# Cross-engine waits and Pool ordering in a raw-Bass graph layer: constant setup, projection banks, score-phase hand-over and staging of z blocks

A Trainium2 kernel in raw Bass, reviewed for correctness before it was run.

## The reference

~~~python
import numpy as np
import jax
import jax.numpy as jnp
def _softmax(x, axis=-1):
    return jax.nn.softmax(x, axis=axis)
def _gelu(x):
    return jax.nn.gelu(x, approximate=True)
def _silu(x):
    return jax.nn.silu(x)
def _sigmoid(x):
    return jax.nn.sigmoid(x)
def _layernorm(x, axis=-1, eps=1e-05):
    m = jnp.mean(x, axis=axis, keepdims=True)
    v = jnp.var(x, axis=axis, keepdims=True)
    return (x - m) / jnp.sqrt(v + eps)
def _scatter_add(tgt, idx, src, axis=0):
    return tgt.at[idx].add(src)
def _segment_sum(src, seg, n):
    return jax.ops.segment_sum(src, seg, n)
kernel_name = 'mk_adj_resnorm_d1_adj_r2_369131'
def setup_inputs(seed: int=0):
    np.random.seed(seed)
    _w = jnp.asarray
    def _rec_inputs():
        import jax
        import jax.numpy as jnp
        _gk = jax.random.key(seed)
        x = -9.806e-05 + 1 * jax.random.normal(jax.random.fold_in(_gk, 1), (8192, 128), jnp.float32)
        _a = jax.random.bernoulli(jax.random.fold_in(_gk, 2), 0.00195312, (8192, 8192))
        _a = jnp.logical_or(_a, jnp.swapaxes(_a, -1, -2))
        _a = jnp.logical_or(_a, jnp.eye(8192, dtype=bool))
        _af = _a.astype(jnp.float32)
        _af = _af * jax.random.uniform(jax.random.fold_in(_gk, 3), (8192, 8192), jnp.float32, 0.05, 1)
        adj = _af
        return (x, adj)
    x, adj = _rec_inputs()
    def _L0_gnn_setup():
        import jax, jax.numpy as jnp
        import numpy as np
        def _lap_mul(A, x):
            d = 1.0 / jnp.sqrt(jnp.sum(A, axis=-1))
            return d[:, None] * (A @ (d[:, None] * x))
        key = jax.random.key(seed)
        k1, k2, k3, k4, k5, k6 = jax.random.split(key, 6)
        N, D_IN, D_OUT = (2048, 128, 128)
        x = jax.random.normal(k1, (N, D_IN), dtype=jnp.float32)
        A = jax.random.uniform(k2, (N, N), dtype=jnp.float32)
        s1 = 1.0 / np.sqrt(D_IN)
        W1 = jax.random.uniform(k3, (D_IN, D_OUT), minval=-s1, maxval=s1, dtype=jnp.float32)
        b1 = jax.random.uniform(k4, (D_OUT,), minval=-s1, maxval=s1, dtype=jnp.float32)
        W2 = jax.random.uniform(k5, (D_IN, D_OUT), minval=-s1, maxval=s1, dtype=jnp.float32)
        b2 = jax.random.uniform(k6, (D_OUT,), minval=-s1, maxval=s1, dtype=jnp.float32)
        return {'x': x, 'A': A, 'W1': W1, 'b1': b1, 'W2': W2, 'b2': b2, 'sigma': 1, 'k': 4}
    _L0_gnn_all = _L0_gnn_setup()
    _L0_gnn_in = {k: v for k, v in _L0_gnn_all.items() if k in ('W1', 'b1', 'W2', 'b2')}
    del _L0_gnn_all
    return {'x': x, 'adj': adj, 'L0_gnn_W1': _L0_gnn_in['W1'], 'L0_gnn_b1': _L0_gnn_in['b1'], 'L0_gnn_W2': _L0_gnn_in['W2'], 'L0_gnn_b2': _L0_gnn_in['b2']}
def reference(x, adj, L0_gnn_W1, L0_gnn_b1, L0_gnn_W2, L0_gnn_b2):
    import jax
    import jax.numpy as jnp
    def _L0_gnn_ref(x, A, W1, b1, W2, b2, sigma, k):
        import jax, jax.numpy as jnp
        import numpy as np
        def _lap_mul(A, x):
            d = 1.0 / jnp.sqrt(jnp.sum(A, axis=-1))
            return d[:, None] * (A @ (d[:, None] * x))
        z = _lap_mul(A, x) @ W1 + b1
        z = jax.nn.leaky_relu(z, negative_slope=0.1)
        sq = jnp.sum(z * z, axis=-1)
        d2 = sq[:, None] + sq[None, :] - 2.0 * (z @ z.T)
        d2 = jnp.maximum(d2, 0.0)
        S = jnp.sqrt(d2 + 1e-10)
        S = jnp.exp(-S / (2.0 * sigma))
        order = jnp.argsort(-S, axis=-1)
        ranks = jnp.argsort(order, axis=-1)
        S = jnp.where(ranks < k, S, 0.0)
        A2 = S + A
        out = _lap_mul(A2, x) @ W2 + b2
        return out
    x = _layernorm(x + _L0_gnn_ref(x, adj, L0_gnn_W1, L0_gnn_b1, L0_gnn_W2, L0_gnn_b2, 1, 4), axis=-1)
    return x
_drawn_inputs = setup_inputs
def setup_inputs(seed=0):
    import zlib
    import numpy as np
    out = dict(_drawn_inputs(seed))
    spreads = {}
    factors = {}
    for name, (base, spread) in spreads.items():
        noise = np.random.default_rng([zlib.crc32(name.encode()), seed]).standard_normal(out[name].shape)
        drawn = base * np.exp(spread * noise) if base else spread * noise
        out[name] = jnp.asarray(drawn.astype(out[name].dtype))
    for name, factor in factors.items():
        out[name] = (out[name] * factor).astype(out[name].dtype)
    return out
~~~

## The kernel before

This version failed with a data race:

~~~text
RaceCondition: Serialization hazard (Pool instruction with Q7 core 4 writing SBUF partitions 64-79 then Pool instruction with Q7 core 0 writing SBUF partitions 64-79): the earlier instruction is Pool instruction #10 and engine Pool is only synchronized with Pool instructions through #8 when the current instruction issues; two Q7 cores both reading, or both writing, the same 16 SBUF partitions at the same time can corrupt data and hang the Pool engine (seen on trn2 hardware). Make the Pool engine wait for the earlier instruction's completion before it issues the current one.
Earlier instruction:
I-4820 :  PL TensorScalarAffineSelect out=[dt.float32@ident_set:[[128, 128], [1, 128]]] in=[R[Pool_val_1065353216_4821], dt.float32@ident_set:[[128, 128], [1, 128]]] base=0 pattern=[[-1, 128]] channel_multiplier=1 compare_op=AluOpType.not_equal fill_value=nan  update:S[neg_step]++1
Current instruction:
I-4824 :  PL Memset out=[dt.bfloat16@negsel_set+8192:[[128, 1], [1, 128]]] mode=Const constant=49024  update:S[neg_step]++1
~~~

~~~python
from contextlib import ExitStack
import concourse.bass as bass
from concourse import mybir
P = 128
N = 8192
D = 128
NB = N // P
SB = 1024
NS = N // SB
BS = SB // P
CH = 512
HB = BS // 2
RING = 3
TOPK = 4
EPS_D2 = 1e-10
EPS_LN = 1e-5
ALU = mybir.AluOpType
ACT = mybir.ActivationFunctionType
AX = mybir.AxisListType
F32 = mybir.dt.float32
BF16 = mybir.dt.bfloat16
U32 = mybir.dt.uint32
TILES_A = NS * NS
TILES_B = NS * (NS - 1) // 2
C0 = TILES_A + TILES_B
QB = NS * (NS + 1) // 2
QC = QB + TILES_B
def gnn_kernel(nc, at, xt, x, w1, b1, w2, b2, out, q_dram):
    with ExitStack() as ctx:
        def sb(name, shape, dt=F32):
            return ctx.enter_context(nc.sbuf_tensor(name, shape, dt))
        def sem(name):
            return ctx.enter_context(nc.semaphore(name))
        ring = sb("ring", [P, RING, BS, SB])
        Y = sb("Y", [P, NB, D])
        U = sb("U", [P, N])
        sqp = sb("sqp", [P, N], BF16)
        ystage = sb("ystage", [P, 2, HB, D])
        ptmp = sb("ptmp", [P, 2, CH])
        part = sb("part", [P, SB])
        rsum = sb("rsum", [P, SB])
        diag = sb("diag", [P, BS, P])
        ztmp = sb("ztmp", [P, CH])
        xts = sb("xts", [P, 2, CH])
        ident = sb("ident", [P, P])
        ones = sb("ones", [P, P])
        negsel = sb("negsel", [P, P], BF16)
        w2s = sb("w2s", [P, D])
        b1s = sb("b1s", [P, 1])
        b2b = sb("b2b", [P, 1, D])
        rn = sb("rn", [P, NB])
        dn = sb("dn", [P, NB])
        sqn = sb("sqn", [P, NB])
        d2n = sb("d2n", [P, NB])
        mhalf = sb("mhalf", [P, NB])
        top8 = sb("top8", [P, 2, 8])
        idx8 = sb("idx8", [P, 2, 8], U32)
        gidx = sb("gidx", [P, 2, TOPK], U32)
        stat = sb("stat", [P, 4, BS])
        w1s = diag[:, 0, :]
        b2r = diag[0:1, 1, :]
        zsq, resid = part, rsum
        rows = [ring[:, q, :, :].rearrange("p b i -> p (b i)") for q in range(2)]
        zst = rsum[:, 0:2 * P].rearrange("p (q i) -> p q i", q=2)
        topv = part[:, 0:NB * TOPK].rearrange("p (b k) -> p b k", k=TOPK)
        S = part[:, NB * TOPK:2 * NB * TOPK].rearrange("p (b k) -> p b k", k=TOPK)
        topi = part[:, 2 * NB * TOPK:3 * NB * TOPK].bitcast(U32).rearrange("p (b k) -> p b k", k=TOPK)
        acc, gsum, xin, obuf, osq, gath = (U[:, t * SB:(t + 1) * SB] for t in range(6))
        gsum, xin, obuf, osq = (v.rearrange("p (b d) -> p b d", b=BS) for v in (gsum, xin, obuf, osq))
        G = gath.rearrange("p (q k d) -> p q k d", q=2, k=TOPK)
        ps = ctx.enter_context(nc.psum_tensor("ps", [P, 8, CH], F32))
        PROD, BC, SQ, SMALL = 0, 2, 4, 6
        half_sem = [sem(f"half_sem{s}") for s in range(2 * RING)]
        half_loaded = sem("half_loaded")
        consts_in = sem("consts_in")
        const_step = sem("const_step")
        neg_step = sem("neg_step")
        xt_sem = [sem(f"xt_sem{q}") for q in range(2)]
        proj_done = sem("proj_done")
        proj_used = sem("proj_used")
        staged = [sem(f"staged{h}") for h in range(2)]
        w0_used = sem("w0_used")
        chunk_done = [sem(f"chunk_done{c}") for c in range(2)]
        evicted = [sem(f"evicted{c}") for c in range(2)]
        added = [sem(f"added{c}") for c in range(2)]
        part_done = sem("part_done")
        row_step = sem("row_step")
        rnat_done = sem("rnat_done")
        rn_copied = sem("rn_copied")
        d_ready = sem("d_ready")
        y_ready = sem("y_ready")
        u_done = sem("u_done")
        diag_ready = sem("diag_ready")
        bc_done = sem("bc_done")
        z_step = sem("z_step")
        zsq_ready = sem("zsq_ready")
        sq_done = sem("sq_done")
        sqn_copied = sem("sqn_copied")
        split_step = sem("split_step")
        z_staged = sem("z_staged")
        scores_done = sem("scores_done")
        banks_free = sem("banks_free")
        max_done = sem("max_done")
        row_free = sem("row_free")
        top_kept = sem("top_kept")
        dist_step = sem("dist_step")
        root_done = sem("root_done")
        s_ready = sem("s_ready")
        deg_step = sem("deg_step")
        d2_ready = sem("d2_ready")
        q_ready = sem("q_ready")
        q_stored = sem("q_stored")
        gidx_ready = sem("gidx_ready")
        g_sem = [sem(f"g_sem{q}") for q in range(2)]
        g_step = sem("g_step")
        turned = sem("turned")
        x_loaded = sem("x_loaded")
        ln_step = sem("ln_step")
        rstd_ready = sem("rstd_ready")
        out_stored = sem("out_stored")
        Z_OPS, SPLIT_OPS, LN_OPS = 6, 5, 11
        def products_before(n):
            if n >= TILES_A:
                return QB + n - TILES_A
            i, r = divmod(n, NS)
            return i * (i + 1) // 2 + max(0, r - (NS - 1 - i))
        def over(column, n):
            return column.rearrange("p (b a) -> p b a", a=1).to_broadcast([P, BS, n])
        x_rows = x.rearrange("(i b p) d -> i p b d", b=BS, p=P)
        out_rows = out.rearrange("(i b p) d -> i p b d", b=BS, p=P)
        block = ctx.enter_context(nc.Block())
        @block.sync
        def _(sp):
            for dst, src in ((w1s, w1), (w2s[:, :], w2), (b1s[:, :], b1), (b2r, b2)):
                sp.dma_start(dst, src).then_inc(consts_in, 16)
            def pass_on(slot, h, turn):
                sp.wait_ge(half_sem[2 * slot + h], turn * 16 + 16)
                sp.sem_inc(half_loaded, 1)
            tiles = [(i, r) for i in range(NS) for r in range(NS)]
            tiles += [(NS - 1 - m, r) for m in range(1, NS) for r in range(m)]
            for n, (i, r) in enumerate(tiles):
                slot = n % RING
                if n >= RING:
                    sp.wait_ge(part_done, min(n - RING + 1, TILES_A))
                    if products_before(n - RING + 1):
                        sp.wait_ge(chunk_done[1], products_before(n - RING + 1))
                for h in range(2):
                    sp.dma_start(ring[:, slot, h * HB:(h + 1) * HB, :],
                                 at[i * NS + r, :, h * HB:(h + 1) * HB, :]).then_inc(half_sem[2 * slot + h], 16)
                    if n:
                        pass_on((n - 1) % RING, h, (n - 1) // RING)
            for h in range(2):
                pass_on((C0 - 1) % RING, h, (C0 - 1) // RING)
            def tile_c(c, t, g):
                slot, before = (C0 + t) % RING, (C0 + t - 1) % RING
                sp.wait_ge(chunk_done[1], c + (QC - RING + 1))
                for h in range(2):
                    sp.dma_start(ring[:, slot, h * HB:(h + 1) * HB, :],
                                 at[c, :, h * HB:(h + 1) * HB, :]).then_inc(half_sem[2 * slot + h], 16)
                    if not (isinstance(c, int) and c == 0):
                        pass_on(before, h, g + (C0 + t - 1) // RING)
            tile_c(0, 0, 0)
            sp.wait_ge(row_free, 2 + NB)
            tile_c(1, 1, 0)
            tile_c(2, 2, 0)
            with sp.Fori(1, NS * NS // RING) as g:
                for t in range(RING):
                    tile_c(g * RING + t, t, g)
            tile_c(NS * NS - 1, 0, NS * NS // RING)
            for h in range(2):
                pass_on((C0 + NS * NS - 1) % RING, h, (C0 + NS * NS - 1) // RING)
        @block.tensor
        def _(pe):
            def project(s0, w):
                with pe.Fori(0, NB // (2 * HB)) as g:
                    for q in range(2):
                        pe.wait_ge(xt_sem[q], g * 16 + (s0 // 2 * 16 + 16))
                        if s0 + q:
                            pe.wait_ge(proj_used, g * 2 + (s0 + q))
                        for b in range(HB):
                            mm = pe.matmul(ps[:, BC + q, b * D:(b + 1) * D], xts[:, q, b * P:(b + 1) * P],
                                           w, start=True, stop=True)
                        mm.then_inc(proj_done, 1)
            def product(q, n):
                for c in range(2):
                    if not (isinstance(q, int) and q == 0):
                        pe.wait_ge(evicted[c], q)
                    for b in range(BS):
                        if c == 0 and b % HB == 0:
                            pe.wait_ge(half_loaded, n * 2 + (1 + b // HB))
                            pe.wait_ge(staged[b // HB], q + 1)
                        mm = pe.matmul(ps[:, PROD + c, :], ystage[:, b // HB, b % HB, :],
                                       ring[:, n % RING, b, c * CH:(c + 1) * CH],
                                       start=(b == 0), stop=(b == BS - 1))
                        if c == 1 and b == HB - 1:
                            mm.then_inc(w0_used, 1)
                    mm.then_inc(chunk_done[c], 1)
            def spread_d(f):
                pe.wait_ge(diag_ready, f + 1)
                if f:
                    pe.wait_ge(z_step, Z_OPS * f)
                for c in range(2):
                    mm = pe.matmul(ps[:, BC + c, :], ones[:, :],
                                   diag[:, c * HB:(c + 1) * HB, :].rearrange("p b i -> p (b i)"),
                                   start=True, stop=True)
                mm.then_inc(bc_done, 1)
            def squares(f):
                pe.wait_ge(zsq_ready, f + 1)
                if f:
                    pe.wait_ge(split_step, SPLIT_OPS * f)
                    pe.wait_ge(sqn_copied, f)
                for c in range(2):
                    pe.matmul(ps[:, SQ + c, :], ones[:, :], zsq[:, c * CH:(c + 1) * CH], start=True, stop=True)
                for b in range(BS):
                    mm = pe.matmul(ps[:, SMALL, b:b + 1], zsq[:, b * P:(b + 1) * P], ones[:, 0:1],
                                   start=True, stop=True)
                mm.then_inc(sq_done, 1)
            pe.wait_ge(const_step, 2)
            pe.wait_ge(consts_in, 64)
            pe.matmul(ps[:, SMALL, 0:D], ones[0:1, :], b2r, start=True, stop=True).then_inc(proj_done, 1)
            project(0, w1s)
            pe.wait_ge(proj_used, 1)
            for i in range(NS):
                q0 = i * (i + 1) // 2
                if i:
                    with pe.Fori(0, i) as k:
                        product(k + q0, k + (NS * i + NS - 1 - i))
                pe.wait_ge(row_step, NS * (i + 1))
                if i:
                    pe.wait_ge(rn_copied, i)
                for b in range(BS):
                    mm = pe.matmul(ps[:, SMALL, b:b + 1], rsum[:, b * P:(b + 1) * P], ones[:, 0:1],
                                   start=True, stop=True)
                mm.then_inc(rnat_done, 1)
                product(q0 + i, NS * i + NS - 1)
            pe.wait_ge(proj_used, 1 + NB // HB)
            spread_d(0)
            pe.wait_ge(rn_copied, NS)
            for m in range(1, NS):
                q0 = QB + m * (m - 1) // 2
                with pe.Fori(0, m) as k:
                    product(k + q0, k + (q0 - QB + TILES_A))
                squares(m - 1)
                spread_d(m)
            pe.wait_ge(z_step, Z_OPS * NS - 1)
            project(NB // HB, w2s[:, :])
            squares(NS - 1)
            pe.wait_ge(split_step, SPLIT_OPS * NS)
            with pe.Fori(0, NB // 2) as g:
                for q in range(2):
                    pe.wait_ge(z_staged, g * 2 + (q + 1))
                    for cc in range(NS):
                        pair = 2 * (cc % 2)
                        pe.wait_ge(banks_free, g * (2 * NS) + (NS * q + cc + 1))
                        for c in range(2):
                            cols = slice((2 * cc + c) * CH, (2 * cc + c + 1) * CH)
                            pe.matmul(ps[:, pair + c, :], zst[:, q, :], U[:, cols], start=True, stop=False)
                            mm = pe.matmul(ps[:, pair + c, :], negsel[:, :], sqp[:, cols], start=False, stop=True)
                        mm.then_inc(scores_done, 1)
            pe.wait_ge(banks_free, 2 + NS * NB)
            with pe.Fori(0, NS) as i:
                with pe.Fori(0, NS) as r:
                    product(i * NS + r + QC, i * NS + r + C0)
                for c in range(2):
                    pe.wait_ge(added[c], i * NS + (QC + NS))
                pe.wait_ge(ln_step, i * LN_OPS)
                for b in range(BS):
                    mm = pe.transpose(ps[:, BC + b // HB, (b % HB) * P:(b % HB + 1) * P],
                                      acc[:, b * P:(b + 1) * P], ident[:, :])
                mm.then_inc(turned, 1)
        @block.scalar
        def _(act):
            def load_xt(s, q):
                act.dma_start(xts[:, q, :], xt[:, bass.ds(s * CH, CH)]).then_inc(xt_sem[q], 16)
            def keep_projection(s, q):
                act.wait_ge(proj_done, s + 2)
                act.activation(Y[:, bass.ds((s % (NB // HB)) * HB, HB), :].rearrange("p b d -> p (b d)"),
                               ps[:, BC + q, :], ACT.Copy).then_inc(proj_used, 1)
            def stage(q, j, h):
                if not (isinstance(q, int) and q == 0):
                    act.wait_ge(chunk_done[1] if h else w0_used, q)
                act.activation(ystage[:, h, :, :], Y[:, bass.ds(j * BS + h * HB, HB), :],
                               ACT.Copy).then_inc(staged[h], 1)
            def evict(q, c):
                act.wait_ge(chunk_done[c], q + 1)
                if not (isinstance(q, int) and q == 0):
                    act.wait_ge(added[c], q)
                act.activation(ptmp[:, c, :], ps[:, PROD + c, :], ACT.Copy).then_inc(evicted[c], 1)
            def step(q, j):
                for h in range(2):
                    evict(q - 1, h)
                    stage(q, j, h)
            def first(q, j):
                for h in range(2):
                    stage(q, j, h)
            def flush(q):
                for c in range(2):
                    evict(q, c)
            load_xt(0, 0)
            load_xt(1, 1)
            act.wait_ge(proj_done, 1)
            act.activation(b2b[:, 0, :], ps[:, SMALL, 0:D], ACT.Copy).then_inc(proj_used, 1)
            with act.Fori(0, NB // HB // 2) as g:
                for q in range(2):
                    keep_projection(g * 2 + q, q)
                    load_xt((g * 2 + (q + 2)) % (NB // HB), q)
            for i in range(NS):
                q0 = i * (i + 1) // 2
                if i:
                    first(q0, 0)
                if i > 1:
                    with act.Fori(1, i) as k:
                        step(k + q0, k)
                act.wait_ge(rnat_done, i + 1)
                act.activation(rn[:, i * BS:(i + 1) * BS], ps[:, SMALL, 0:BS], ACT.Copy).then_inc(rn_copied, 1)
                if i:
                    flush(q0 + i - 1)
                act.wait_ge(y_ready, i + 1)
                first(q0 + i, i)
                flush(q0 + i)
            def square(f):
                act.wait_ge(z_step, Z_OPS * (f + 1))
                if f:
                    act.wait_ge(sq_done, f)
                act.activation(zsq[:, :], U[:, (NS - 1 - f) * SB:(NS - f) * SB],
                               ACT.Square).then_inc(zsq_ready, 1)
            def keep_squares(f):
                act.wait_ge(sq_done, f + 1)
                act.activation(sqn[:, (NS - 1 - f) * BS:(NS - f) * BS], ps[:, SMALL, 0:BS],
                               ACT.Copy).then_inc(sqn_copied, 1)
            act.wait_ge(row_step, NS * NS)
            for m in range(1, NS):
                q0 = QB + m * (m - 1) // 2
                first(q0, NS - m)
                square(m - 1)
                if m > 1:
                    with act.Fori(1, m) as k:
                        step(k + q0, k + (NS - m))
                flush(q0 + m - 1)
                keep_squares(m - 1)
            for h in range(2):
                act.wait_ge(staged[h], QC)
            square(NS - 1)
            with act.Fori(0, NB // HB // 2 - 1) as g:
                for q in range(2):
                    keep_projection(g * 2 + (q + NB // HB), q)
                    load_xt(g * 2 + (q + 2), q)
            for q in range(2):
                keep_projection(2 * NB // HB - 2 + q, q)
            keep_squares(NS - 1)
            act.wait_ge(split_step, SPLIT_OPS * NS)
            act.sem_inc(banks_free, 2)
            with act.Fori(0, NB // 2) as g:
                for q in range(2):
                    act.wait_ge(row_free, g * 2 + (q + 1))
                    for cc in range(NS):
                        act.wait_ge(scores_done, g * (2 * NS) + (NS * q + cc + 1))
                        act.activation(rows[q][:, cc * SB:(cc + 1) * SB],
                                       ps[:, 2 * (cc % 2):2 * (cc % 2) + 2, :].rearrange("p c i -> p (c i)"),
                                       ACT.Copy).then_inc(banks_free, 1)
            act.wait_ge(dist_step, 2)
            act.activation(S, topv, ACT.Sqrt).then_inc(root_done, 1)
            act.wait_ge(root_done, 1)
            act.activation(S, S, ACT.Exp, scale=-0.5).then_inc(s_ready, 1)
            for j in range(NS):
                act.wait_ge(q_ready, j + 1)
                act.dma_start(q_dram[j * SB:(j + 1) * SB, :].rearrange("(b p) d -> p b d", p=P),
                              Y[:, j * BS:(j + 1) * BS, :]).then_inc(q_stored, 16)
            with act.Fori(0, NS) as i:
                first(i * NS + QC, (i + 1) % NS)
                with act.Fori(1, NS) as r:
                    step(i * NS + r + QC, (i + 1 + r) % NS)
                flush(i * NS + (QC + NS - 1))
            act.wait_ge(q_stored, 16 * NS)
        @block.vector
        def _(dve):
            with dve.Fori(0, NS) as i:
                for first in (True, False):
                    def sum_tile(n):
                        dve.wait_ge(half_loaded, n * 2 + 2)
                        dve.wait_ge(row_step, n)
                        dve.tensor_reduce(part[:, :], ring[:, n % RING, :, :].rearrange("p b i -> p i b"),
                                          AX.X, ALU.add).then_inc(part_done, 1)
                        dve.wait_ge(part_done, n + 1)
                    if first:
                        sum_tile(i * NS)
                        dve.wait_ge(rnat_done, i)
                        dve.tensor_copy(rsum[:, :], part[:, :]).then_inc(row_step, 1)
                    else:
                        with dve.Fori(1, NS) as r:
                            sum_tile(i * NS + r)
                            dve.tensor_tensor(rsum[:, :], rsum[:, :], part[:, :], ALU.add).then_inc(row_step, 1)
            dve.wait_ge(rnat_done, NS)
            with dve.Fori(0, NS) as f:
                sup = (f * (NS - 1) + (NS - 1)) % NS
                dve.wait_ge(bc_done, f + 1)
                dve.wait_ge(u_done, f + 1)
                for c in range(2):
                    u = U[:, bass.ds(sup * SB + c * CH, CH)]
                    dve.wait_ge(z_step, f * Z_OPS + 3 * c)
                    dve.tensor_tensor(ztmp[:, :], u, ps[:, BC + c, :], ALU.mult).then_inc(z_step, 1)
                    dve.wait_ge(z_step, f * Z_OPS + (3 * c + 1))
                    dve.tensor_scalar(ztmp[:, :], ztmp[:, :], b1s[:, :], None, ALU.add).then_inc(z_step, 1)
                    dve.wait_ge(z_step, f * Z_OPS + (3 * c + 2))
                    dve.scalar_tensor_tensor(out=u, in0=ztmp[:, :], scalar=0.1, in1=ztmp[:, :],
                                             op0=ALU.mult, op1=ALU.max).then_inc(z_step, 1)
                dve.wait_ge(sq_done, f + 1)
                sq = ps[:, SQ:SQ + 2, :].rearrange("p c i -> p (c i)")
                cols = bass.ds(sup * SB, SB)
                dve.tensor_copy(sqp[:, cols], sq).then_inc(split_step, 1)
                for t, p0 in enumerate((64, 96)):
                    dve.wait_ge(split_step, f * SPLIT_OPS + (2 * t + 1))
                    dve.tensor_tensor(resid[p0:P, :], sq[p0:P, :] if t == 0 else resid[p0:P, :],
                                      sqp[p0:P, cols], ALU.subtract).then_inc(split_step, 1)
                    dve.wait_ge(split_step, f * SPLIT_OPS + (2 * t + 2))
                    dve.tensor_copy(sqp[p0:P, cols], resid[p0:P, :]).then_inc(split_step, 1)
            dve.wait_ge(sq_done, NS)
            dve.sem_inc(row_free, 2)
            with dve.Fori(0, NB // 2) as g:
                for q in range(2):
                    dve.wait_ge(banks_free, g * (2 * NS) + (NS * (q + 1) + 2))
                    dve.wait_ge(top_kept, g * 4 + 2 * q)
                    dve.max(top8[:, q, :], rows[q]).then_inc(max_done, 1)
                    dve.wait_ge(max_done, g * 2 + (q + 1))
                    dve.max_index(idx8[:, q, :], top8[:, q, :], rows[q]).then_inc(row_free, 1)
                    dve.tensor_copy(topv[:, bass.ds(g * 2 + q, 1), :], top8[:, q:q + 1, 0:TOPK]).then_inc(top_kept, 1)
                    dve.wait_ge(row_free, g * 2 + (q + 3))
                    dve.tensor_copy(topi[:, bass.ds(g * 2 + q, 1), :], idx8[:, q:q + 1, 0:TOPK]).then_inc(top_kept, 1)
            dve.wait_ge(top_kept, 2 * NB)
            dve.wait_ge(sqn_copied, NS)
            dve.tensor_tensor(topv, sqn.rearrange("p (b a) -> p b a", a=1).to_broadcast([P, NB, TOPK]), topv,
                              ALU.subtract).then_inc(dist_step, 1)
            dve.wait_ge(dist_step, 1)
            dve.tensor_scalar(topv, topv, 0.0, EPS_D2, ALU.max, ALU.add).then_inc(dist_step, 1)
            dve.wait_ge(s_ready, 1)
            dve.tensor_reduce(d2n[:, :], S, AX.X, ALU.add).then_inc(deg_step, 1)
            dve.wait_ge(deg_step, 1)
            dve.tensor_tensor(d2n[:, :], d2n[:, :], rn[:, :], ALU.add).then_inc(deg_step, 1)
            dve.wait_ge(d2_ready, 1)
            dve.wait_ge(proj_used, 1 + 2 * NB // HB)
            for j in range(NS):
                yj = Y[:, j * BS:(j + 1) * BS, :]
                dve.tensor_tensor(yj, yj, over(d2n[:, j * BS:(j + 1) * BS], D), ALU.mult).then_inc(q_ready, 1)
            dve.tensor_copy(gidx[:, 0, :], topi[:, 0, :]).then_inc(gidx_ready, 1)
            with dve.Fori(0, NS) as i:
                with dve.Fori(0, BS // 2) as rr:
                    for t in range(2):
                        blk = i * BS + rr * 2 + t
                        dve.wait_ge(g_step, blk * TOPK)
                        dve.tensor_copy(gidx[:, 1 - t:2 - t, :],
                                        topi[:, bass.ds((blk + 1) % NB, 1), :]).then_inc(gidx_ready, 1)
                        dve.wait_ge(g_sem[t], (i * (BS // 2) + rr + 1) * (16 * TOPK))
                        gs = gsum[:, bass.ds(rr * 2 + t, 1), :].rearrange("p a d -> p (a d)")
                        for k in range(TOPK):
                            sk = S[:, bass.ds(blk, 1), k:k + 1].rearrange("p a k -> p (a k)")
                            if k == 0:
                                dve.tensor_scalar(gs, G[:, t, k, :], sk, None, ALU.mult).then_inc(g_step, 1)
                            else:
                                dve.wait_ge(g_step, blk * TOPK + k)
                                dve.scalar_tensor_tensor(out=gs, in0=G[:, t, k, :], scalar=sk, in1=gs,
                                                         op0=ALU.mult, op1=ALU.add).then_inc(g_step, 1)
                steps = [0]
                def ln(instruction):
                    instruction.then_inc(ln_step, 1)
                    steps[0] += 1
                    dve.wait_ge(ln_step, i * LN_OPS + steps[0])
                d2i = d2n[:, bass.ds(i * BS, BS)]
                dve.wait_ge(turned, i + 1)
                dve.wait_ge(g_step, (i + 1) * (BS * TOPK))
                o = obuf.rearrange("p b d -> p (b d)")
                ln(dve.tensor_tensor(o, ps[:, BC:BC + 2, :].rearrange("p c i -> p (c i)"),
                                     gsum.rearrange("p b d -> p (b d)"), ALU.add))
                ln(dve.tensor_tensor(obuf, obuf, over(d2i, D), ALU.mult))
                dve.wait_ge(x_loaded, (i + 1) * 16)
                ln(dve.tensor_tensor(xin, xin, b2b[:, :, :].to_broadcast([P, BS, D]), ALU.add))
                ln(dve.tensor_tensor(obuf, obuf, xin, ALU.add))
                ln(dve.tensor_reduce(stat[:, 0, :], obuf, AX.X, ALU.add))
                ln(dve.tensor_scalar(stat[:, 1, :], stat[:, 0, :], 1.0 / D, None, ALU.mult))
                ln(dve.tensor_tensor(obuf, obuf, over(stat[:, 1, :], D), ALU.subtract))
                dve.wait_ge(out_stored, i * 16)
                ln(dve.tensor_tensor(osq, obuf, obuf, ALU.mult))
                ln(dve.tensor_reduce(stat[:, 2, :], osq, AX.X, ALU.add))
                ln(dve.tensor_scalar(stat[:, 3, :], stat[:, 2, :], 1.0 / D, EPS_LN, ALU.mult, ALU.add))
                dve.wait_ge(rstd_ready, i + 1)
                ln(dve.tensor_tensor(osq, obuf, over(stat[:, 3, :], D), ALU.mult))
        @block.gpsimd
        def _(pool):
            pool.memset(ident[:, :], 0.0).then_inc(const_step, 1)
            pool.memset(ones[:, :], 1.0).then_inc(const_step, 1)
            pool.memset(mhalf[:, :], -0.5).then_inc(const_step, 1)
            pool.memset(negsel[:, :], 0.0).then_inc(const_step, 1)
            pool.wait_ge(const_step, 4)
            pool.affine_select(out=ident[:, :], in_=ident[:, :], compare_op=ALU.not_equal, fill=1.0, base=0,
                               pattern=[[-1, P]], channel_multiplier=1).then_inc(neg_step, 1)
            for p0 in (0, 64, 96):
                pool.memset(negsel[p0:p0 + 1, :], -1.0).then_inc(neg_step, 1)
            pool.wait_ge(neg_step, 4)
            def add(q, row, fresh):
                for c in range(2):
                    u = U[:, row * SB + c * CH:row * SB + (c + 1) * CH]
                    pool.wait_ge(evicted[c], q + 1)
                    if fresh:
                        pool.tensor_copy(u, ptmp[:, c, :]).then_inc(added[c], 1)
                    else:
                        pool.wait_ge(added[c], q)
                        pool.tensor_tensor(u, u, ptmp[:, c, :], ALU.add).then_inc(added[c], 1)
            def inverse_root(v, n):
                return pool.tensor_tensor(v, v, mhalf[:, 0:n], ALU.pow)
            def make_diag(f):
                if f:
                    pool.wait_ge(bc_done, f)
                j = NS - 1 - f
                pool.tensor_tensor(diag[:, :, :],
                                   ident[:, :].rearrange("p (a i) -> p a i", a=1).to_broadcast([P, BS, P]),
                                   over(dn[:, j * BS:(j + 1) * BS], P), ALU.mult).then_inc(diag_ready, 1)
            pool.wait_ge(proj_used, 1 + NB // HB)
            for i in range(NS):
                q0 = i * (i + 1) // 2
                if i > 1:
                    add(q0, i, True)
                if i > 2:
                    with pool.Fori(1, i - 1) as k:
                        add(k + q0, i, False)
                cols = slice(i * BS, (i + 1) * BS)
                pool.wait_ge(rn_copied, i + 1)
                pool.tensor_tensor(dn[:, cols], rn[:, cols], mhalf[:, 0:BS], ALU.pow).then_inc(d_ready, 1)
                pool.wait_ge(d_ready, i + 1)
                pool.tensor_tensor(Y[:, cols, :], Y[:, cols, :], over(dn[:, cols], D), ALU.mult).then_inc(y_ready, 1)
                if i:
                    add(q0 + i - 1, i, i == 1)
                add(q0 + i, i, i == 0)
            for c in range(2):
                pool.wait_ge(added[c], QB)
            pool.sem_inc(u_done, 1)
            make_diag(0)
            for m in range(1, NS):
                make_diag(m)
                q0 = QB + m * (m - 1) // 2
                with pool.Fori(0, m) as k:
                    add(k + q0, NS - 1 - m, False)
                for c in range(2):
                    pool.wait_ge(added[c], q0 + m)
                pool.sem_inc(u_done, 1)
            pool.wait_ge(split_step, SPLIT_OPS * NS)
            with pool.Fori(0, NB // 2) as g:
                for q in range(2):
                    if q == 0:
                        pool.wait_ge(scores_done, g * (2 * NS))
                    else:
                        pool.wait_ge(scores_done, g * (2 * NS))
                    zb = U[:, bass.ds((g * 2 + q) * P, P)]
                    pool.tensor_tensor(zst[:, q, :], zb, zb, ALU.add).then_inc(z_staged, 1)
            pool.wait_ge(deg_step, 2)
            inverse_root(d2n[:, :], NB).then_inc(d2_ready, 1)
            pool.wait_ge(q_stored, 16 * NS)
            def gather(i, r, t):
                pool.wait_ge(gidx_ready, i * BS + r + 1)
                for k in range(TOPK):
                    pool.indirect_dma_start(G[:, t, k, :], None, q_dram,
                                            bass.IndirectOffsetOnAxis(ap=gidx[:, t, k:k + 1], axis=0)
                                            ).then_inc(g_sem[t], 16)
            with pool.Fori(0, NS) as i:
                q0 = i * NS + QC
                pool.wait_ge(ln_step, i * LN_OPS)
                pool.dma_start(xin, x_rows[bass.ds(i, 1), :, :, :].rearrange("i p b d -> (i p) b d")
                               ).then_inc(x_loaded, 16)
                gather(i, 0, 0)
                pool.wait_ge(turned, i)
                add(q0, 0, True)
                gather(i, 1, 1)
                with pool.Fori(1, BS // 2) as rr:
                    for t in range(2):
                        add(q0 + rr * 2 + (t - 1), 0, False)
                        gather(i, rr * 2 + t, t)
                add(q0 + (NS - 1), 0, False)
                pool.wait_ge(ln_step, i * LN_OPS + (LN_OPS - 1))
                inverse_root(stat[:, 3, :], BS).then_inc(rstd_ready, 1)
                pool.wait_ge(ln_step, (i + 1) * LN_OPS)
                pool.dma_start(out_rows[bass.ds(i, 1), :, :, :].rearrange("i p b d -> (i p) b d"),
                               osq).then_inc(out_stored, 16)
            pool.wait_ge(out_stored, 16 * NS)
def kernel(x, adj, L0_gnn_W1, L0_gnn_b1, L0_gnn_W2, L0_gnn_b2):
    import numpy as np
    import concourse.bacc as bacc
    from concourse.bass_utils import run_bass_kernel_spmd
    a = np.asarray(adj).reshape(NS, SB, NS, BS, P).transpose(0, 2, 4, 3, 1)
    tiles = np.empty((NS * NS, P, BS, SB), a.dtype)
    for i in range(NS):
        for r in range(NS):
            tiles[i * NS + r] = a[i, (i + 1 + r) % NS]
    x = np.ascontiguousarray(x)
    arrays = {
        "at": tiles,
        "xt": np.ascontiguousarray(x.T),
        "x": x,
        "w1": np.ascontiguousarray(L0_gnn_W1),
        "b1": np.ascontiguousarray(L0_gnn_b1).reshape(D, 1),
        "w2": np.ascontiguousarray(L0_gnn_W2),
        "b2": np.ascontiguousarray(L0_gnn_b2).reshape(1, D),
    }
    nc = bacc.Bacc("TRN2", target_bir_lowering=False, num_devices=1)
    ins = [nc.dram_tensor(name, a.shape, F32, kind="ExternalInput").ap() for name, a in arrays.items()]
    out = nc.dram_tensor("out", [N, D], F32, kind="ExternalOutput").ap()
    q_dram = nc.dram_tensor("q_dram", [N, D], F32).ap()
    gnn_kernel(nc, *ins, out, q_dram)
    r = run_bass_kernel_spmd(nc, [arrays], core_ids=[0])
    return r.results[0]["out"]
~~~

## The change

The kernel runs a two-pass normalised-adjacency graph layer with a top-4 similarity graph, a residual and a layer norm, with every semaphore written by hand. This revision makes Pool wait between the identity select and each single-row write of `negsel`, and makes every projection step wait for its PSUM bank. It has ScalarE confirm its own evictions before it hands banks 0–3 to the score phase, and it re-stages a doubled z block only after the matmuls of the block two earlier are done. A helper, `plain`, puts a bare semaphore increment between some waits and the instruction that follows.

~~~diff
--- before.py
+++ after.py
@@ -117,16 +117,19 @@
         x_loaded = sem("x_loaded")
         ln_step = sem("ln_step")
         rstd_ready = sem("rstd_ready")
         out_stored = sem("out_stored")
+        passed = sem("passed")
         Z_OPS, SPLIT_OPS, LN_OPS = 6, 5, 11
         def products_before(n):
             if n >= TILES_A:
                 return QB + n - TILES_A
             i, r = divmod(n, NS)
             return i * (i + 1) // 2 + max(0, r - (NS - 1 - i))
         def over(column, n):
             return column.rearrange("p (b a) -> p b a", a=1).to_broadcast([P, BS, n])
+        def plain(engine):
+            engine.sem_inc(passed, 1)
         x_rows = x.rearrange("(i b p) d -> i p b d", b=BS, p=P)
         out_rows = out.rearrange("(i b p) d -> i p b d", b=BS, p=P)
         block = ctx.enter_context(nc.Block())
         @block.sync
@@ -174,10 +177,9 @@
             def project(s0, w):
                 with pe.Fori(0, NB // (2 * HB)) as g:
                     for q in range(2):
                         pe.wait_ge(xt_sem[q], g * 16 + (s0 // 2 * 16 + 16))
-                        if s0 + q:
-                            pe.wait_ge(proj_used, g * 2 + (s0 + q))
+                        pe.wait_ge(proj_used, g * 2 + (s0 + q))
                         for b in range(HB):
                             mm = pe.matmul(ps[:, BC + q, b * D:(b + 1) * D], xts[:, q, b * P:(b + 1) * P],
                                            w, start=True, stop=True)
                         mm.then_inc(proj_done, 1)
@@ -348,8 +350,11 @@
             for q in range(2):
                 keep_projection(2 * NB // HB - 2 + q, q)
             keep_squares(NS - 1)
             act.wait_ge(split_step, SPLIT_OPS * NS)
+            act.wait_ge(proj_used, 1 + 2 * NB // HB)
+            for c in range(2):
+                act.wait_ge(evicted[c], QC)
             act.sem_inc(banks_free, 2)
             with act.Fori(0, NB // 2) as g:
                 for q in range(2):
                     act.wait_ge(row_free, g * 2 + (q + 1))
@@ -412,17 +417,20 @@
                     dve.wait_ge(split_step, f * SPLIT_OPS + (2 * t + 1))
                     dve.tensor_tensor(resid[p0:P, :], sq[p0:P, :] if t == 0 else resid[p0:P, :],
                                       sqp[p0:P, cols], ALU.subtract).then_inc(split_step, 1)
                     dve.wait_ge(split_step, f * SPLIT_OPS + (2 * t + 2))
+                    plain(dve)
                     dve.tensor_copy(sqp[p0:P, cols], resid[p0:P, :]).then_inc(split_step, 1)
             dve.wait_ge(sq_done, NS)
             dve.sem_inc(row_free, 2)
             with dve.Fori(0, NB // 2) as g:
                 for q in range(2):
                     dve.wait_ge(banks_free, g * (2 * NS) + (NS * (q + 1) + 2))
                     dve.wait_ge(top_kept, g * 4 + 2 * q)
+                    plain(dve)
                     dve.max(top8[:, q, :], rows[q]).then_inc(max_done, 1)
                     dve.wait_ge(max_done, g * 2 + (q + 1))
+                    plain(dve)
                     dve.max_index(idx8[:, q, :], top8[:, q, :], rows[q]).then_inc(row_free, 1)
                     dve.tensor_copy(topv[:, bass.ds(g * 2 + q, 1), :], top8[:, q:q + 1, 0:TOPK]).then_inc(top_kept, 1)
                     dve.wait_ge(row_free, g * 2 + (q + 3))
                     dve.tensor_copy(topi[:, bass.ds(g * 2 + q, 1), :], idx8[:, q:q + 1, 0:TOPK]).then_inc(top_kept, 1)
@@ -491,16 +499,18 @@
             pool.memset(negsel[:, :], 0.0).then_inc(const_step, 1)
             pool.wait_ge(const_step, 4)
             pool.affine_select(out=ident[:, :], in_=ident[:, :], compare_op=ALU.not_equal, fill=1.0, base=0,
                                pattern=[[-1, P]], channel_multiplier=1).then_inc(neg_step, 1)
-            for p0 in (0, 64, 96):
+            for t, p0 in enumerate((0, 64, 96)):
+                pool.wait_ge(neg_step, t + 1)
                 pool.memset(negsel[p0:p0 + 1, :], -1.0).then_inc(neg_step, 1)
             pool.wait_ge(neg_step, 4)
             def add(q, row, fresh):
                 for c in range(2):
                     u = U[:, row * SB + c * CH:row * SB + (c + 1) * CH]
                     pool.wait_ge(evicted[c], q + 1)
                     if fresh:
+                        plain(pool)
                         pool.tensor_copy(u, ptmp[:, c, :]).then_inc(added[c], 1)
                     else:
                         pool.wait_ge(added[c], q)
                         pool.tensor_tensor(u, u, ptmp[:, c, :], ALU.add).then_inc(added[c], 1)
@@ -541,21 +551,23 @@
                 for c in range(2):
                     pool.wait_ge(added[c], q0 + m)
                 pool.sem_inc(u_done, 1)
             pool.wait_ge(split_step, SPLIT_OPS * NS)
-            with pool.Fori(0, NB // 2) as g:
+            def double(b, q):
+                zb = U[:, bass.ds(b * P, P)]
+                pool.tensor_tensor(zst[:, q, :], zb, zb, ALU.add).then_inc(z_staged, 1)
+            for q in range(2):
+                double(q, q)
+            with pool.Fori(0, NB // 2 - 1) as g:
                 for q in range(2):
-                    if q == 0:
-                        pool.wait_ge(scores_done, g * (2 * NS))
-                    else:
-                        pool.wait_ge(scores_done, g * (2 * NS))
-                    zb = U[:, bass.ds((g * 2 + q) * P, P)]
-                    pool.tensor_tensor(zst[:, q, :], zb, zb, ALU.add).then_inc(z_staged, 1)
+                    pool.wait_ge(scores_done, g * (2 * NS) + NS * (q + 1))
+                    double(g * 2 + (q + 2), q)
             pool.wait_ge(deg_step, 2)
             inverse_root(d2n[:, :], NB).then_inc(d2_ready, 1)
             pool.wait_ge(q_stored, 16 * NS)
             def gather(i, r, t):
                 pool.wait_ge(gidx_ready, i * BS + r + 1)
+                plain(pool)
                 for k in range(TOPK):
                     pool.indirect_dma_start(G[:, t, k, :], None, q_dram,
                                             bass.IndirectOffsetOnAxis(ap=gidx[:, t, k:k + 1], axis=0)
                                             ).then_inc(g_sem[t], 16)
@@ -575,8 +587,9 @@
                 add(q0 + (NS - 1), 0, False)
                 pool.wait_ge(ln_step, i * LN_OPS + (LN_OPS - 1))
                 inverse_root(stat[:, 3, :], BS).then_inc(rstd_ready, 1)
                 pool.wait_ge(ln_step, (i + 1) * LN_OPS)
+                plain(pool)
                 pool.dma_start(out_rows[bass.ds(i, 1), :, :, :].rearrange("i p b d -> (i p) b d"),
                                osq).then_inc(out_stored, 16)
             pool.wait_ge(out_stored, 16 * NS)
 def kernel(x, adj, L0_gnn_W1, L0_gnn_b1, L0_gnn_W2, L0_gnn_b2):
~~~

## The check

The check is the build for the chip, then a run in the instruction-level simulator with its race detector on. The run must end, and the outputs must be finite and agree with the reference within bounds. The ways it can end:

A. it passes
B. a data race: two accesses to the same memory (SBUF, PSUM or DRAM) that nothing orders, a PSUM bank conflict among them
C. a semaphore race: a wait that different increments can meet, or an increment or clear that is not ordered with a wait and can change what the wait sees
D. deadlock or hang: instructions wait on each other for ever, whether the build finds the cycle, the simulator stops, or the run times out
E. NaN or inf turns up in an output or on the way
F. wrong values: finite, but they differ from the reference by more than the check allows
G. a read of memory that was never written or still holds another tile's data, or an access out of bounds
H. the build refuses the kernel: no space, an operand or instruction that the hardware rules do not allow, or a check of the builder such as low-precision accumulation
I. the chip stops the program with an error

## The review, before the run

**Reported hazard.** `affine_select` raises `neg_step` to 1, and each row memset now follows `pool.wait_ge(neg_step, t + 1)`. The three writes at partitions 0, 64 and 96 are therefore serial, and `wait_ge(neg_step, 4)` closes the group. No other Pool compute instruction starts off partition 0, so cores keep to their own partitions.

**Projection banks.** `proj_used` is 1 after `b2b` and s+2 after projection s is kept. Step s reuses the bank of s−2, so it needs `proj_used >= s`, which is exactly `g * 2 + (s0 + q)`. The second round starts after `z_step` 47, and the last DVE read of bank BC+1 is op 46. `xt_sem[q]` reaches 9×16 in round one and 16×16 in round two, which matches the waits.

**Hand-over to scores.** Banks 0–3 last belonged to evictions (`evicted[c]` = 64 = QC) and projections (`proj_used` = 33). ScalarE waits on both before `sem_inc(banks_free, 2)`. Score step s needs `banks_free >= s+1`, which is the eviction of s−2, the same bank pair. The total is 514, as PE awaits before pass C.

**zst.** Blocks 0 and 1 are staged first. The loop then has 31 trips, waits `g*16 + 8*(q+1)` and writes block 2g+q+2, giving 64 increments. PE has finished block t before its slot is rewritten. The alias with `resid` is closed by `split_step` 40.

**Ring.** Tile n waits for the sum and the products of tile n−3. In pass C, `c + 62` equals product index n−31 plus one. `half_sem` turns are exact: tile 92 is slot 2, turn 30. Score rows occupy slots 0 and 1, and `row_free >= 66` guards their reload. Only slot 2 is prefetched early.

**ystage, ptmp, PROD.** `w0_used`, `chunk_done[1]`, `evicted` and `added` each count one per product. The ScalarE, PE and Pool orders agree at every row change: the rn copy precedes the flush of q0+i−1, and PE needs no flush before its row-sum matmuls. No cycle found.

**Phase B.** `u_done`, `diag_ready`, `bc_done`, `z_step`, `zsq_ready`, `sq_done`, `split_step` and `sqn_copied` advance in step for f = 0..7. SMALL, SQ and BC rewrites each wait for their reader.

**Top-4.** `top_kept >= 2t` protects `top8` and `idx8`. `max_done` and `row_free >= t+3` order the same-engine reads.

**Gather.** `gidx_ready >= blk+1` follows `g_step >= 4(blk−1)`, so G's slot is consumed. DVE overwrites a `gidx` slot only after waiting for all 64 counts of the gather that used it. `q_stored` is awaited only at its full 128.

**Layer norm.** There are eleven `ln` steps and LN_OPS is 11. `turned`, `rstd_ready`, `x_loaded` and `out_stored` match per trip. All U aliases are reused only after scores are finished, through `q_stored` or `evicted`.

**Memory and values.** SBUF needs about 206 KiB of the roughly 208 KiB per partition that the Trainium skill's page "SBUF — State Buffer" gives as usable. Every partition of `sqp` is written, so `negsel` zeros meet finite data. The hi, mid and lo bf16 parts rebuild the squares to fp32 accuracy. Row, column and gather indices agree. A few near-tie swaps at rank 4/5 should be too rare to matter.

**Least trust.** `passed` is incremented by both DVE and Pool, but nothing waits on it, so no wait can be met wrongly. The other weak spot is Pool's indirect DMA issued while the preceding `add` may still run. They touch different bytes, and only special core-level modelling of the index read would object. The earlier run stopped so early that the later phases have had no test.

Chances: A 63%, B 14%, C 4%, D 5%, E 1%, F 5%, G 2%, H 4%, I 2%.

Forecast: A

## The result

The version passed the check.

## Why

**Constant setup on Pool.** The earlier run decides this part. It stopped where a Q7 core 0 write to partitions 64-79, the `negsel` memset, followed `affine_select` on `ident`, with Pool synchronised only through #8. The tensors differ, but the rule concerns the 16 partitions. By that message, a memset starting at partition 64 is served by core 0, while the full-height select serves those partitions with core 4.

`pool.wait_ge(neg_step, t + 1)` now asks for 1, 2 and 3 before the three row memsets. The select is therefore complete before the first of them, and each memset before the next. `pool.wait_ge(neg_step, 4)` holds later full-height Pool work. Dropping the new wait restores the failing order.

**Projection banks.** `proj_used` is 1 after `b2b` and gains one per kept projection. At step s the wait `g * 2 + (s0 + q)` asks for s, so projections up to s−2, the last projection that can have used the bank, are kept. The old guard `if s0 + q:` is a Python test made once. For `s0 = 0, q = 0` it dropped the wait on all eight trips, although from the second trip on bank BC was being reused. `xt_sem` does not replace the wait, since the reload is only issued after the copy, not after its completion. Whether that alone would have failed is not run.

**Hand-over to scores.** The first two counts of `banks_free` come from `sem_inc`, which is not the completion of an earlier activation. `act.wait_ge(proj_used, 1 + 2 * NB // HB)` asks for 33, so the last reads of banks 2 and 3 are over before PE writes them at `cc` = 1. The new `evicted` wait asks for 64. It already followed from `split_step` 40 through `u_done` and `added`, so it is a second lock.

**Restaging zst.** Blocks 0 and 1 go in first. Trip g then writes block 2g+q+2 after `scores_done` reaches 16g + 8(q+1), which is the count once block 2g+q is finished. There are 31 trips, g = 0 to 30, so the last blocks are 62 and 63 and `z_staged` ends at 64. The old waits of 16g were also sufficient, and stricter than needed for q = 0. Keeping 16g with the new block numbers would have allowed an overwrite of a block still being read.

**Gather slots.** `gidx_ready >= b + 1` means the index copy for block b is done. For b ≥ 1 that copy waited for `g_step >= 4(b−1)`, so G's slot was already consumed. The DMA's index reads finish before the slot is rewritten, because DVE has first waited for all 64 counts of that gather.

**Accumulation flags.** The SMALL columns, projections and transposes are single matmuls with nothing to add. Products and score pairs have one `start` and then accumulate in their own bank, so no open group is cleared by another.

**What is not settled.** The earlier run ended during constant setup, so it says nothing on whether the edits to projection, hand-over or staging were needed. No run that got past that point leaves one of them out. The use of `plain` is not shown either: it raises `passed` 248 times by count, no wait reads it, and the only run without it is the earlier one, which stopped during constant setup. The pass shows that the checked outputs agreed within bounds, not how many rank-4 choices match the reference.

## On a chip

ScalarE's table-based square root and exponential run after the picks are made; the pass leaves open how the chip's own rounding in the scores acts on near-ties for the fourth neighbour. The Trainium skill's page "ScalarE: Activation LUTs" reports `exp` off by up to 165 ULP. That the score rounding could change a pick is an inference from the code, and no chip run is shown.

## The review in hindsight

The forecast was right. The step that decided it is in "Reported hazard": the review matched `neg_step` 1, 2 and 3 to the three memsets, and added that no other Pool compute instruction starts off partition 0. With the closing wait for 4, these settle the reported case and the rest of its family among Pool's compute instructions. The bank count for `proj_used` and the staging count `g*16 + 8*(q+1)` were worked with real values and also hold.

One thin spot is real. The review named the gather's indirect DMA beside a running `add` as a weak spot, and left it open with "only special core-level modelling of the index read would object". It had already noted that `gidx` is overwritten only after all 64 counts. That line orders DVE's rewrite of `gidx` after the index reads, not the indirect DMA after the `add` in front of it, and `plain(pool)`, a bare increment without waiters, does not order them either. The passing run raised no objection there.

It also treats the two new waits before `sem_inc(banks_free, 2)` alike. Tracing `split_step` back through `u_done` and `added` shows that the `evicted` wait was already implied, while the `proj_used` wait was not.

## What to carry to other kernels

When Pool instructions start at different partitions, compare them by the 16-partition groups their Q7 cores touch, not by tensor: the run above failed between writes to two different tensors. Put a completion wait between such instructions.

A Python `if` that skips a wait inside a hardware loop skips it on every trip, so check the later trips too. A bare semaphore increment does not prove that the engine's earlier work is finished, which is also the rule on the Trainium skill's page "PSUM — Partial Sum Buffer"; wait on the count attached to that work before handing a bank over.
